# A change to a kernel

A Trainium2 kernel in raw Bass. Each change is traced through the code before it is run; then its result is given, and at the end why.

## The inputs

From the reference program:

~~~python
kernel_name = 'mk_gnn_ffn_d1_gnn_r16_d39c63'
~~~

The reference program's inputs, by name, type and shape:

~~~text
x: float32 [6250, 256]
src: int32 [100000]
dst: int32 [100000]
L0_gnn_W: float32 [256, 256]
L0_gnn_att_src: float32 [8, 32]
L0_gnn_att_dst: float32 [8, 32]
L0_gnn_bias: float32 [256]
L0_gnn_W_res: float32 [256, 256]
L0_gnn_ln1_g: float32 [256]
L0_gnn_ln1_b: float32 [256]
L0_gnn_ln2_g: float32 [256]
L0_gnn_ln2_b: float32 [256]
L0_gnn_ffn_w1: float32 [256, 1024]
L0_gnn_ffn_b1: float32 [1024]
L0_gnn_ffn_w2: float32 [1024, 256]
L0_gnn_ffn_b2: float32 [256]
L0_ffn_Wr: float32 [256, 8]
L0_ffn_br: float32 [8]
L0_ffn_ln_g: float32 [8, 256]
L0_ffn_ln_b: float32 [8, 256]
L0_ffn_W1: float32 [8, 256, 1024]
L0_ffn_b1: float32 [8, 1024]
L0_ffn_W2: float32 [8, 1024, 256]
L0_ffn_b2: float32 [8, 256]
~~~

## The kernel

This version passes the check below. Parts that the changes do not touch are left out, as marked.

~~~python
from contextlib import ExitStack
import concourse.bass as bass
from concourse import mybir
F32 = mybir.dt.float32
I32 = mybir.dt.int32
BF16 = mybir.dt.bfloat16
U32 = mybir.dt.uint32
F32R = mybir.dt.float32r
ALU = mybir.AluOpType
ACT = mybir.ActivationFunctionType
AX = mybir.AxisListType
P = 128
# ... lines 13 to 15 left out
def build(nc, x, src, dst, gW, att_src, att_dst, g_bias, gW_res, ln1_g, ln1_b, ln2_g, ln2_b,
          f_w1, f_b1, f_w2, f_b2, Wr, br, ln_g, ln_b, W1, b1, W2, b2, out):
    N, D = x.shape
    HEADS, HD = att_src.shape
    HID = f_w1.shape[1]
    E = Wr.shape[1]
    KC = D // P
    MC = HID // P
# ... lines 24 to 28 left out
    GS = 8
# ... lines 30 to 32 left out
    GT = 2 * GS
    HC = HD + 1
    AGG = HEADS * HC
    ROW = AGG + HEADS
# ... lines 37 to 40 left out
    CAP = -(-N // SLOT) * SLOT + SLOT
    XROW = D + 1 + E
    SQ = 32
    assert SLOT // SQ * KC * SQ == 2 * D
    NGB = 4
    ctx = ExitStack()
    with ctx:
        pe, dve, act, pool, sp = nc.tensor, nc.vector, nc.scalar, nc.gpsimd, nc.sync
        def sem(name):
            return ctx.enter_context(nc.semaphore(name))
# ... lines 51 to 70 left out
        PIECE = 512
        NPIECE = 2 * WSZ // PIECE
        split_w = dram("split_w", [E + 1, 2, 2, P, WSZ])
        bank = [ctx.enter_context(nc.psum_tensor(f"bank{i}", [P, 512], F32)) for i in range(8)]
        def keep(name, shape, dt=F32):
            return ctx.enter_context(nc.sbuf_tensor(name, shape, dt))
# ... lines 77 to 96 left out
        def sb1(name, shape, dt=F32):
            return early.enter_context(nc.sbuf_tensor(name, shape, dt))
        OH0 = NGB * GT * ROW
        OT0 = OH0 + 2 * GT * P
        edge_mem = sb1("edge_mem", [P, OT0 + 2 * GT * P])
        def part(offset, *shape):
            return cut(edge_mem, offset, *shape)
        def half_part(offset):
            return part(offset, GT * P // 2).bitcast(BF16).rearrange("p (t n) -> p t n", n=P)
        gath = [part(i * GT * ROW, GT, ROW) for i in range(NGB)]
        onehot = [part(OH0 + i * GT * P, GT, P) for i in range(2)]
        onehot16 = [half_part(OT0 + i * GT * P // 2) for i in range(2)]
        onehot_t = [half_part(OT0 + (2 + i) * GT * P // 2) for i in range(2)]
        o = 2 * GT * ROW
# ... lines 111 to 118 left out
        assert o + 3 * D <= OH0 and KC * P == D
        src_col = sb1("src_col", [P, NK * P, 2], I32)
        dst_col = sb1("dst_col", [P, NK * P, 2])
        last_col = sb1("last_col", [P, NK * P, 2])
        win_row = sb1("win_row", [1, NSTEP], I32)
        win_delta = sb1("win_delta", [1, NG, GS], I32)
        win_word = sb1("win_word", [1, NG], I32)
        g1 = sb1("g1", [P, 2, KC])
        node_sum = [[sb1(f"node_{name}{i}", shape) for name, shape in (("stats", [P, 4, 6]), ("mv", [P, 4, 2]), ("root", [P, 4]))]
                    for i in range(2)]
        Wres = sb1("Wres", [P, KC, D])
        bias_row = sb1("bias_row", [1, D])
        xn_in, res_out = [[sb1(f"{n}{i}", [P, D]) for i in range(2)] for n in ("xn_in", "res_out")]
# ... lines 132 to 140 left out
        assert PB0 + 1600 + 4 * NK * EB + 16 <= OT0 + 2 * GT * P
        src_f = rows_i[:, :, :].bitcast(F32)
        count = sb1("count", [P, 4 * 5])
        kf, tf, wf = count[:, 0:NK], count[:, NK:2 * NK], count[:, 2 * NK:3 * NK]
        kcol = sb1("kcol", [P, NK], I32)
        tk_i = sb1("tk_i", [P, NK], I32)
        iota_i = part(OT0 + 2 * GT * P - P, P).bitcast(I32)
        seg_new = [sb1(f"seg_new{i}", [HEADS * GS, EB]) for i in range(2)]
# ... lines 149 to 160 stand in the diff
        exponent = sb1("exponent", [P, GT + GS, HEADS])
        score, scale_arg = exponent[:, 0:GT, :], exponent[:, GT:GT + GS, :]
        piece_full = [sb1(f"piece_full{i}", [P, PIECE]) for i in range(2)]
        piece_hi, piece_lo = ([sb1(f"piece_{n}{i}", [P, PIECE], F32R) for i in range(2)] for n in ("hi", "lo"))
        early.close()
        SBUF_END = 229344
# ... lines 167 to 180 left out
        def sb2(name, shape, dt=F32):
            return middle.enter_context(nc.sbuf_tensor(name, shape, dt))
        BUF = GT * ROW
# ... lines 184 to 187 left out
        assert NG >= NGB and KC * HID * 2 <= BUF and 17 * D <= BUF and MC * 512 <= BUF
# ... lines 189 to 213 left out
        both = sb2("both", [P, 4, E], BF16)
# ... lines 215 to 222 left out
        def sb3(name, shape, dt=F32):
            return late.enter_context(nc.sbuf_tensor(name, shape, dt))
# ... lines 225 to 248 left out
        pool_const, dve_const, dve_step, act_step, pool_step = (
            sem(n) for n in ("pool_const", "dve_const", "dve_step", "act_step", "pool_step"))
# ... lines 251 to 264 left out
        gathered = [sem(f"gathered{i}") for i in range(NGB)]
        seg_loaded = [sem(f"seg_loaded{i}") for i in range(2)]
        oh_ready, oh_turned, oht_ready, oh_wide = sem("oh_ready"), sem("oh_turned"), sem("oht_ready"), sem("oh_wide")
        asrc_ready, asrc_turned = sem("asrc_ready"), sem("asrc_turned")
        scanned, masked = sem("scanned"), sem("masked")
        cand_turned, cand_high, cand_left, cand_middle, cand_split = (
            sem(n) for n in ("cand_turned", "cand_high", "cand_left", "cand_middle", "cand_split"))
        maxima_made, maxima_read = sem("maxima_made"), sem("maxima_read")
        scale_taken, parts_ready = sem("scale_taken"), sem("parts_ready")
        edge_vals, scored, weights_ready, weighted = sem("edge_vals"), sem("scored"), sem("weights_ready"), sem("weighted")
        summed, added = sem("summed"), sem("added")
        edge_setup = sem("edge_setup")
# ... lines 277 to 279 left out
        def nodes_sp():
# ... lines 281 to 283 left out
            for s, vec in enumerate((att_src, att_dst)):
                sp.dma_start(att[:, s, :], vec.rearrange("h d -> (h d)").unsqueeze(0).to_broadcast([P, D])).then_inc(const_loaded, 16)
# ... lines 286 to 328 left out
        def step(ins):
            ins.then_inc(dve_step, 1)
            dve_steps[0] += 1
            return dve_steps[0]
        def stats_of(srcs, which):
            stats, mv, _ = norm_bufs[which]
# ... lines 335 to 341 left out
            return dve.tensor_scalar(mv[:, 0:n, 1], mv[:, 0:n, 1], EPS, None, ALU.add)
        def normalize(j, to, xt, which):
            _, mv, rstd = norm_bufs[which]
            return dve.tensor_scalar(to, xt, mv[:, j, 0:1], rstd[:, j:j + 1], ALU.subtract, ALU.mult)
        def inverse_root(n, which):
            _, mv, rstd = norm_bufs[which]
            return pool.tensor_tensor(rstd[:, 0:n], mv[:, 0:n, 1], neg_half[:, 0:n], ALU.pow)
        def nodes_dve():
# ... lines 350 to 354 left out
            dve.memset(win[:, :, 0:AGG].rearrange("p w (h c) -> p w h c", c=HC)[:, :, :, HD:HC], 1.0).then_inc(win_set, 1)
# ... lines 356 to 372 left out
        def attention_columns():
            dve.wait_ge(const_loaded, 16 * n_const)
            for k in range(KC):
                for s in range(2):
# ... lines 377 to 379 left out
                    ins = dve.tensor_reduce(Wc[:, k, D + s * HEADS:D + (s + 1) * HEADS],
                                            att_tmp.rearrange("p (h d) -> p h d", d=HD), AX.X, ALU.add)
# ... lines 382 to 386 left out
        def node_stats(b):
            stats, mv, _ = node_sum[b % 2]
# ... lines 389 to 396 left out
            dve.tensor_scalar(mv[:, 0:n, 1], mv[:, 0:n, 1], 1.0 + EPS, EPS * EPS, ALU.mult, ALU.add).then_inc(stats_ready, 1)
        def node_norm(b):
            _, mv, root = node_sum[b % 2]
            dve.wait_ge(root_ready, b + 1)
            for j in range(tiles_of(b)):
                xt = xs[b % 3][:, j, :]
                ins = dve.tensor_scalar(xt, xt, mv[:, j, 0:1], root[:, j:j + 1], ALU.subtract, ALU.mult)
            ins.then_inc(normed, 1)
        def nodes_pool():
# ... lines 406 to 413 left out
            assert NS % 2 == 0
            pool.iota(slot_number[:, :].rearrange("o (i s) -> o i s", s=2), pattern=[[1, NS // 2], [NS // 2, 2]], base=0, channel_multiplier=0).then_inc(pool_const, 1)
            for i in range(NB + 2):
                if i < NB:
                    n = tiles_of(i)
                    _, mv, root = node_sum[i % 2]
# ... lines 420 to 424 left out
        def nodes_pe():
            pe.wait_ge(pool_const, 7)
            for i in range(NB + 2):
                if 1 <= i <= NB:
                    b = i - 1
                    pe.wait_ge(normed, b + 1)
                    for k in range(KC):
                        if b >= 1:
                            pe.wait_ge(xnT_ready, KC * (b - 1) + k + 1)
                        for j in range(tiles_of(b)):
                            ins = pe.transpose(bank[k][:, j * P:(j + 1) * P], xs[b % 3][:, j, k * P:(k + 1) * P], ident[:, :])
                        ins.then_inc(x_turned, 1)
                prep_pe(i)
                if i >= 2:
# ... lines 439 to 441 left out
                    for j in range(tiles_of(b)):
# ... lines 443 to 445 left out
                        for k in range(KC):
                            ins = pe.matmul(bank[2 + w % 3][:, 0:D + 2 * HEADS], xnT[b % 2][:, k, j * P:(j + 1) * P],
                                            Wc[:, k, :], start=(k == 0), stop=(k == KC - 1))
                        ins.then_inc(h_made, 1)
        def nodes_act():
            for i in range(NB + 2):
                if 1 <= i <= NB:
# ... lines 453 to 458 left out
                    for k in range(KC):
                        act.wait_ge(x_turned, KC * b + k + 1)
                        act.activation(xnT[b % 2][:, k, 0:n * P], bank[k][:, 0:n * P], ACT.Identity,
                                       scale=g1[:, 0, k:k + 1], bias=g1[:, 1, k:k + 1]).then_inc(xnT_ready, 1)
                if i >= 2:
                    b = i - 2
                    act.wait_ge(win_set, 2)
                    for j in range(tiles_of(b)):
                        w = 4 * b + j
                        act.wait_ge(h_made, w + 1)
                        act.copy(win[:, w, 0:AGG].rearrange("p (h c) -> p h c", c=HC)[:, :, 0:HD],
                                 bank[2 + w % 3][:, 0:D].rearrange("p (h d) -> p h d", d=HD))
                        act.copy(win[:, w, AGG:WROW], bank[2 + w % 3][:, D:D + 2 * HEADS]).then_inc(h_kept, 1)
        dst_rows = dst.rearrange("(b e) -> b e", e=EB)
        src_rows = src.rearrange("(b e) -> b e", e=EB)
        COLS = (7, 8, 10)
        GATHER_AT = (3, 4)
        assert NK * P <= 512
# ... lines 477 to 487 left out
        def prep_pool(i):
# ... lines 489 to 491 left out
            if i in GATHER_AT:
                pool.wait_ge(steps_located, 1)
                half = -(-NK // 2)
                for c in (range(half), range(half, NK))[GATHER_AT.index(i)]:
                    at = bass.IndirectOffsetOnAxis(ap=tk_i[:, c:c + 1], axis=0)
                    pool.indirect_dma_start(rows_i[:, c, :], None, dst_rows, at).then_inc(rows_gathered, 16)
                    pool.indirect_dma_start(rows_s[:, c, :].bitcast(I32), None, src_rows, at).then_inc(rows_gathered, 16)
        def prep_pe(i):
            if i == 0:
                pe.wait_ge(firsts_ready, 1)
                pe.wait_ge(pool_const, 7)
                pe.matmul(bank[7][:, 0:NEB], ones[0:1, :], first_w[0:1, :], start=True, stop=True).then_inc(firsts_spread, 1)
            if i == 4:
                pe.wait_ge(steps_located, 2)
                for c in range(NK):
                    ins = pe.matmul(bank[7][0:1, c * P:(c + 1) * P], wf[:, c:c + 1], ident[:, :], start=True, stop=True)
                ins.then_inc(win_spread, 1)
            if i in COLS:
# ... lines 510 to 513 left out
                at = COLS.index(i)
                for j in range(2):
                    if at >= 1:
                        pe.wait_ge(cols_copied, 2 * (at - 1) + j + 1)
                    for c in range(NK):
                        source = (src_f[:, c, j * P:(j + 1) * P], rows_d[:, c, 1 + j * P:1 + (j + 1) * P],
                                  rows_n[:, c, j * P:(j + 1) * P])[at]
                        ins = pe.transpose(bank[5 + j][:, c * P:(c + 1) * P], source, ident[:, :])
                    ins.then_inc(cols_turned, 1)
        def prep_dve(i):
            if i == 0:
# ... lines 525 to 532 left out
                dve.tensor_tensor(first_w[0:1, :], first_w[0:1, :], iota_b[0:1, 0:NEB], ALU.add).then_inc(firsts_ready, 1)
            if i in COUNT_AT:
# ... lines 535 to 539 left out
                for c in (range(half), range(half, NK))[COUNT_AT.index(i)]:
                    t = step(dve.tensor_scalar(le, bank[7][:, 0:NEB], kf[:, c:c + 1], None, ALU.is_le))
                    dve.wait_ge(dve_step, t)
                    t = step(dve.tensor_reduce(tf[:, c:c + 1], le, AX.X, ALU.add))
                    dve.wait_ge(dve_step, t)
            if i == COUNT_AT[1]:
                t = step(dve.tensor_scalar(tf, tf, -1.0, None, ALU.add))
                dve.wait_ge(dve_step, t)
                dve.tensor_copy(tk_i[:, :], tf).then_inc(steps_located, 1)
                t = step(dve.tensor_tensor(wf, kf, tf, ALU.subtract))
# ... lines 550 to 552 left out
            if i == 9:
                wr = win_row[:, :].rearrange("o (g k) -> o g k", k=GS)
                dve.wait_ge(win_spread, 1)
                t = step(dve.tensor_copy(win_row[:, :], bank[7][0:1, 0:NSTEP]))
                dve.wait_ge(dve_step, t)
                t = step(dve.tensor_tensor(win_delta[:, :, 1:GS], wr[:, :, 1:GS], wr[:, :, 0:1].to_broadcast([1, NG, GS - 1]), ALU.subtract))
# ... lines 559 to 565 left out
            if i == 6:
# ... lines 567 to 569 left out
                for c in range(NK):
                    t = step(dve.tensor_scalar(rows_d[:, c, 1:EB + 1], rows_i[:, c, :], kf[:, c:c + 1], None, ALU.subtract))
# ... lines 572 to 577 left out
            if i in COLS:
                target = (src_col, dst_col, last_col)[COLS.index(i)]
                for j in range(2):
                    dve.wait_ge(cols_turned, 2 * COLS.index(i) + j + 1)
                    dve.tensor_copy(target[:, :, j], bank[5 + j][:, 0:NK * P]).then_inc(cols_copied, 1)
            if i == 9:
                dve.wait_ge(steps_stored, 16)
# ... lines 585 to 592 stand in the diff
        assert NT <= NG
        n_small = 1 + KC + 3 + 3 * E
        n_table = 16 * NB
        QUART = GT // 4
        LATE = [(3 * QUART + k, 3 * QUART + k + 1) for k in range(QUART)]
        PIECES_M = [(0, QUART), (QUART, 2 * QUART), (2 * QUART, 3 * QUART)] + LATE
# ... lines 599 to 609 left out
        def load_piece(i):
# ... lines 611 to 613 left out
            at, width = q // part * whole, min(columns, PIECE)
            if i >= 2:
                sp.wait_ge(piece_low, i - 1)
            sp.dma_start(piece_full[i % 2][:, :].rearrange("p (k c) -> p k c", k=whole),
                         W_pieces[which][e][:, at:at + whole, q % part * width:(q % part + 1) * width]).then_inc(piece_loaded[i % 2], 16)
# ... lines 619 to 628 left out
        def high_piece(i):
# ... lines 630 to 633 left out
            act.copy(piece_hi[i % 2][:, :], piece_full[i % 2][:, :]).then_inc(piece_high, 1)
# ... lines 635 to 639 left out
        def edges_pool():
            pool.wait_ge(table_written, n_table)
            pool.wait_ge(cols_copied, 2 * 3)
            for g in range(NG):
                if g == 2:
                    turned_all(pool)
                if g >= NGB:
                    pool.wait_ge(summed, GS * (g - NGB) + GS)
                for t in range(GT):
                    k = g * GS + t // 2
                    pool.indirect_dma_start(
                        gath[g % NGB][:, t, :], None, node_table,
                        bass.IndirectOffsetOnAxis(ap=src_col[:, k, t % 2:t % 2 + 1], axis=0)).then_inc(gathered[g % NGB], 16)
        def edges_sp():
            sp.dma_start(br_b[:, :], br.unsqueeze(0).to_broadcast([P, E])).then_inc(small_loaded, 16)
# ... lines 655 to 666 left out
            sp.dma_start(bias_row[:, :], g_bias.unsqueeze(0)).then_inc(res_consts, 16)
# ... lines 668 to 673 left out
            for g in range(NG):
# ... lines 675 to 681 left out
                sp.dma_start(seg_new[g % 2][:, :], step_new[r, :].unsqueeze(1).to_broadcast([GS, HEADS, EB])).then_inc(seg_loaded[g % 2], 16)
                sp.dma_start(seg_last[g % 2][:, :], step_last[r, :].unsqueeze(1).to_broadcast([GS, HEADS, EB])).then_inc(seg_loaded[g % 2], 16)
# ... lines 684 to 706 left out
        def keep_residual(w):
# ... lines 708 to 710 left out
            act.copy(res_out[w % 2][:, :], b_res).then_inc(res_kept, 1)
        def edges_act():
# ... lines 713 to 715 left out
            for g in range(-1, NG + 1):
                n = g + 1
                if n < NG:
                    o16 = onehot16[n % 2]
# ... lines 720 to 722 left out
                    for t in range(GT):
                        k = n * GS + t // 2
                        ins = act.activation(o16[:, t, :], iota16[:, :], ACT.Abs, scale=-1.0, bias=dst_col[:, k, t % 2:t % 2 + 1])
                    ins.then_inc(act_step, 1)
                    act.wait_ge(act_step, n + 1)
                    act.activation(o16, o16, ACT.Relu, scale=-1.0, bias=ones[:, 0:1]).then_inc(oh_ready, 1)
                    if n >= 2:
                        act.wait_ge(edge_vals, n - 1)
                    for q in range(2):
                        act.wait_ge(oh_turned, 2 * n + q + 1)
                        act.copy(onehot_t[n % 2][:, q * GT // 2:(q + 1) * GT // 2, :],
                                 bank[3 + q][:, :].bitcast(BF16).rearrange("p (t n) -> p t n", n=P)).then_inc(oht_ready, 1)
                    for i in pieces_of(n):
                        high_piece(i)
                    gb = gath[n % NGB].rearrange("p (k j) c -> p k j c", j=2)
                    act.wait_ge(gathered[n % NGB], 16 * GT * (n // NGB + 1))
                    if n >= 1:
                        act.wait_ge(asrc_turned, n)
                    act.copy(asrc[:, :, :, :], gb[:, :, :, AGG:ROW].rearrange("p k j h -> p j k h")).then_inc(asrc_ready, 1)
                if n < NG:
# ... lines 743 to 752 stand in the diff
                    if g >= 1:
                        act.wait_ge(weighted, NM * g)
                        act.wait_ge(added, GS * g)
# ... lines 756 to 762 stand in the diff
                    act.wait_ge(oh_ready, g + 1)
                    if g >= 2:
                        act.wait_ge(summed, GS * (g - 2) + GS)
                    act.copy(onehot[g % 2], onehot16[g % 2]).then_inc(oh_wide, 1)
        def edges_pe():
            pe.wait_ge(edge_setup, 1)
# ... lines 769 to 772 left out
            for g in range(-1, NG + 1):
# ... lines 774 to 777 left out
                if n < NG:
                    o16 = onehot16[n % 2]
                    pe.wait_ge(oh_ready, n + 1)
                    for q in range(2):
# ... lines 782 to 785 left out
                        turned = bank[3 + q][:, :].bitcast(BF16)
                        for j in range(GT // 2):
                            ins = pe.transpose(turned[:, j * P:(j + 1) * P], o16[:, q * GT // 2 + j, :], ident16[:, :])
                        ins.then_inc(oh_turned, 1)
                    pe.wait_ge(asrc_ready, n + 1)
                    if n >= 1:
                        pe.wait_ge(cand_left, n)
                    for j in range(2):
                        ins = pe.transpose(b_asrc[0:HEADS * GS, j * P:(j + 1) * P], asrc[:, j, :, :].rearrange("p k h -> p (k h)"), ident[:, :])
                    ins.then_inc(asrc_turned, 1)
                if 0 <= g < NG:
                    pe.wait_ge(parts_ready, g + 1)
                    pe.wait_ge(oht_ready, 2 * g + 2)
# ... lines 799 to 807 stand in the diff
                    for j in range(2):
                        ins = pe.transpose(b_cand[:, EB + j * 64:EB + (j + 1) * 64], seg_max[:, j * P:(j + 1) * P], ident[0:64, 0:64])
                    ins.then_inc(cand_turned, 1)
                if 0 <= g < NT:
                    residual_product(g)
                if n < NG:
                    pe.wait_ge(cand_split, n + 1)
                    if n >= 1:
                        pe.wait_ge(maxima_read, n)
                    if g >= 0:
# ... lines 818 to 826 stand in the diff
            pe.wait_ge(weighted, NM * g + piece_of(2 * k + 1) + 1)
            pe.wait_ge(oh_wide, g + 1)
            if at >= 3:
                pe.wait_ge(added, at - 2)
            for j in range(2):
                ins = pe.matmul(bank[5 + at % 3][:, 0:AGG], onehot[g % 2][:, 2 * k + j, :], gath[g % NGB][:, 2 * k + j, 0:AGG],
                                start=(j == 0), stop=(j == 1))
            ins.then_inc(summed, 1)
        def edges_dve():
            words = {}
            def window(g, k):
                if g not in words:
                    words[g] = dve.value_load(win_word[0:1, g:g + 1], min_val=0, max_val=(1 << 27) - 1)
                w = words[g] & 63
                if k:
# ... lines 842 to 854 stand in the diff
                        dve.wait_ge(dve_step, t)
                    t = step(dve.tensor_copy(old[:, k, :], win[:, w, AGG:WROW]))
                    yield
                    dve.wait_ge(dve_step, t)
                    t = step(dve.tensor_tensor(win[:, w, AGG:ROW], win[:, w, AGG:ROW], newm[:, k, :], ALU.max))
                    yield
# ... lines 861 to 863 left out
                step(dve.tensor_tensor(newm[:, :, :], newm[:, :, :], old[:, :, 0:HEADS], ALU.max))
                t = step(dve.tensor_copy(nodeval[:, :, 0:HEADS], old[:, :, HEADS:2 * HEADS]))
                yield
                dve.wait_ge(dve_step, t)
                for m in (newm[:, :, :], old[:, :, 0:HEADS]):
                    t = step(dve.tensor_tensor(m, m, nodeval[:, :, 0:HEADS], ALU.add))
                yield
                dve.wait_ge(dve_step, t)
                step(dve.scalar_tensor_tensor(nodeval[:, :, HEADS:2 * HEADS], newm[:, :, :], SLOPE, newm[:, :, :], ALU.mult, ALU.max))
# ... lines 873 to 898 stand in the diff
            for g in range(-1, NG + 1):
                n = g + 1
                if g >= 0:
                    small = node_chain(g) if g < NG else iter(())
                    next(small, None)
                    for k in range(GS if g >= 1 else 0):
                        p, at = g - 1, (g - 1) * GS + k
# ... lines 906 to 909 left out
                        acc = win[:, w, 0:AGG]
                        acc_h = acc.rearrange("p (h c) -> p h c", c=HC)
                        dve.wait_ge(weights_ready, p + 1)
                        if at:
                            dve.wait_ge(added, at)
                        t_scaled = step(dve.tensor_tensor(acc_h, acc_h, scale[:, k, :].unsqueeze(2).to_broadcast([P, HEADS, HC]), ALU.mult))
                        next(small, None)
                        dve.wait_ge(dve_step, t_scaled)
                        dve.wait_ge(summed, at + 1)
                        dve.tensor_tensor(acc, acc, bank[5 + at % 3][:, 0:AGG], ALU.add).then_inc(added, 1)
                        next(small, None)
                    for _ in small:
                        pass
                if n < NG:
                    for i in pieces_of(n):
                        low_piece(i)
                    dve.wait_ge(asrc_turned, n + 1)
                    dve.wait_ge(seg_loaded[n % 2], 32 * (n // 2 + 1))
                    if n >= 1:
                        dve.wait_ge(cand_turned, n)
                    dve.tensor_tensor_scan(seg_max[:, :], seg_new[n % 2][:, :], b_asrc[0:HEADS * GS, 0:EB], -BIG, ALU.add, ALU.max).then_inc(scanned, 1)
                    dve.wait_ge(scanned, n + 1)
# ... lines 932 to 939 stand in the diff
                    t = step(dve.tensor_tensor(score[:, :, :], gb[:, :, AGG:ROW], ev[:, :, 0:HEADS], ALU.add))
                    dve.wait_ge(dve_step, t)
                    t = step(dve.scalar_tensor_tensor(score[:, :, :], score[:, :, :], SLOPE, score[:, :, :], ALU.mult, ALU.max))
                    dve.wait_ge(dve_step, t)
                    dve.tensor_tensor(score[:, :, :], score[:, :, :], ev[:, :, HEADS:16], ALU.subtract).then_inc(scored, 1)
# ... lines 945 to 956 stand in the diff
        w1_loaded, w2_loaded, layer_vectors = sem("w1_loaded"), sem("w2_loaded"), sem("layer_vectors")
        layer_pool, layer_dve = sem("layer_pool"), sem("layer_dve")
        res_loaded, rows_loaded, x1_written, dispatched = (
            [sem(f"{n}{i}") for i in range(2)] for n in ("res_loaded", "rows_loaded", "x1_written", "dispatched"))
        tail2_cleared = sem("tail2_cleared")
        m_stats, m_root, m_scaled, z_stats, z_root, z_scaled = (
# ... lines 963 to 976 left out
        def z_bank(b, k):
            return bank[(4 if b < NB - 2 else 0) + k]
# ... lines 979 to 993 left out
        def low(eng, lo, full, hi):
            return eng.tensor_tensor(lo, full, hi.bitcast(F32), ALU.subtract)
# ... lines 996 to 1002 left out
        def layer_sp():
# ... lines 1004 to 1011 left out
            sp.dma_start(g2_row, ln2_g.unsqueeze(0).to_broadcast([P, D])).then_inc(layer_vectors, 16)
# ... lines 1013 to 1015 left out
            sp.wait_ge(added, GS * NG)
            sp.dma_start(cst, f_b2.unsqueeze(0).to_broadcast([P, D])).then_inc(layer_vectors, 16)
            sp.dma_start(ln2_b_row, ln2_b.unsqueeze(0).to_broadcast([P, D])).then_inc(layer_vectors, 16)
# ... lines 1019 to 1051 left out
        def layer_act():
            act.wait_ge(small_loaded, 16 * n_small)
            act.wait_ge(added, GS * NG)
# ... lines 1055 to 1078 left out
        def gelus(b, m):
# ... lines 1080 to 1085 left out
            src_ap = bank[HID_BANK[m % 3]][:, 0:n * P]
            act.activation(hid_full[m % 4][:, 0:n * P], src_ap, ACT.Gelu_apprx_tanh, bias=fb1[:, m:m + 1])
            act.activation(hid_hi[:, m, 0:n * P], src_ap, ACT.Gelu_apprx_tanh, bias=fb1[:, m:m + 1]).then_inc(hid_ready, 1)
        def norm_z(b, i):
            first_, end = z_parts(b)[i]
            act.wait_ge(z_scaled, z_part(b, i))
            act.wait_ge(x1_ready, tiles_before(b) + end)
            if b >= 1 and i == 0:
                act.wait_ge(z_turned, KC * b)
            for j in range(first_, end):
# ... lines 1096 to 1098 left out
        def copy_zT(b):
# ... lines 1100 to 1102 left out
            for k in range(KC):
                act.wait_ge(z_turned, KC * b + k + 1)
                act.copy(zT[:, k, 0:n * P], z_bank(b, k)[:, 0:n * P]).then_inc(zT_ready, 1)
        def scale_outT(b):
# ... lines 1107 to 1111 left out
            for k in range(KC):
                act.wait_ge(out_turned, KC * b + k + 1)
                for d in (outT_full[:, k, 0:n * P], out_hi[i][:, k, 0:n * P]):
                    ins = act.activation(d, bank[k][:, 0:n * P], ACT.Identity, scale=g2[:, 0, k:k + 1], bias=g2[:, 1, k:k + 1])
                ins.then_inc(outT_ready, 1)
        def norm_merged(b):
            _, _, rstd = norm_bufs[0]
# ... lines 1119 to 1129 left out
        def layer_pool_program():
            pool.wait_ge(added, GS * NG)
# ... lines 1132 to 1150 left out
        def z_inverse_root(b, i):
            first_, end = z_parts(b)[i]
            pool.wait_ge(z_stats, 2 * z_part(b, i))
            pool.tensor_tensor(z_rs[:, :, first_:end], z_arg[:, :, first_:end],
                               neg_half[:, 0:2 * (end - first_)].rearrange("p (s t) -> p s t", s=2), ALU.pow).then_inc(z_root, 1)
# ... lines 1156 to 1166 left out
        def layer_pe():
            pe.wait_ge(small_loaded, 16 * n_small)
            pe.wait_ge(added, GS * NG)
# ... lines 1170 to 1188 left out
        def hid_product(b, m):
            n, at = batch_tiles(b), MC * b + m
# ... lines 1191 to 1194 left out
            prev = at - 3 if m >= 3 else MC * (b - 1) + max(q for q in range(MC) if q % 3 == m % 3)
            if prev >= 0:
                pe.wait_ge(hid_ready, prev + 1)
            for k in range(KC):
                ins = split_product(bank[bk][:, 0:n * P], [w[:, k, m * P:(m + 1) * P] for w in (fw1_hi, fw1_lo)],
                                    [a[b % 2][:, k, 0:n * P] for a in (out_hi, out_lo)], k == 0, k == KC - 1)
            ins.then_inc(hid_made, 1)
        def out_product(b, j):
            w, o_ = tiles_before(b) + j, bank[4 + j % 2][:, 0:D]
# ... lines 1204 to 1211 left out
            for m in range(MC):
                if j == 0:
                    pe.wait_ge(hid_low, MC * b + m + 1)
                ins = split_product(o_, [h[:, m, j * P:(j + 1) * P] for h in (hid_hi, hid_lo)],
                                    [w_[:, m, :] for w_ in (fw2_hi, fw2_lo)], m == 0, m == MC - 1)
            ins.then_inc(ff_made, 1)
        def turn_out(b):
            pe.wait_ge(merged, b + 1)
            for k in range(KC):
                if b >= 1:
                    pe.wait_ge(outT_ready, KC * (b - 1) + k + 1)
                for j in range(batch_tiles(b)):
                    ins = pe.transpose(bank[k][:, j * P:(j + 1) * P], rows[b % 4][:, j, k * P:(k + 1) * P], ident[:, :])
# ... lines 1225 to 1258 left out
        def layer_dve_program():
            dve.wait_ge(small_loaded, 16 * n_small)
            dve.wait_ge(added, GS * NG)
# ... lines 1262 to 1264 left out
            def row_stats(b, which, first_, end):
                stats, mv, _ = norm_bufs[which]
# ... lines 1267 to 1273 left out
            def merge(b):
# ... lines 1275 to 1284 left out
                dve.tensor_tensor(r[:, 0:n, :], r[:, 0:n, :], res_in[i][:, 0:n, :], ALU.add).then_inc(res_used, 1)
# ... lines 1286 to 1290 left out
                dve.tensor_scalar(var, var, EPS, None, ALU.add).then_inc(m_stats, 1)
                yield
            def merge_scale(b):
                _, mv, rstd = norm_bufs[0]
# ... lines 1295 to 1297 left out
            def z_statistics(b, i):
                first_, end = z_parts(b)[i]
                dve.wait_ge(x1_ready, tiles_before(b) + end)
# ... lines 1301 to 1303 left out
                dve.tensor_scalar(z_arg[:, 0, first_:end], var, EPS, None, ALU.add).then_inc(z_stats, 1)
                dve.tensor_scalar(z_arg[:, 1, first_:end], var, 1.0 + EPS, EPS * EPS, ALU.mult, ALU.add).then_inc(z_stats, 1)
            def z_scale(b, i):
                first_, end = z_parts(b)[i]
# ... lines 1308 to 1311 left out
            def base(b):
# ... lines 1313 to 1319 left out
                dve.tensor_tensor(r, r, x_in[i][:, 0:n, :], ALU.add).then_inc(base_ready, 1)
# ... lines 1321 to 1327 left out
            def add_ff(b, j):
# ... lines 1329 to 1333 left out
                dve.tensor_tensor(r, r, bank[4 + j % 2][:, 0:D], ALU.add).then_inc(x1_ready, 1)
            def gates_shift(b):
# ... lines 1336 to 1338 left out
                dve.tensor_tensor(p, bank[6][:, 0:n * E].rearrange("p (t e) -> p t e", e=E),
                                  br_b[:, :].unsqueeze(1).to_broadcast([P, n, E]), ALU.add).then_inc(logits_read, 1)
                dve.wait_ge(logits_read, b + 1)
                v(dve.tensor_reduce(tok[:, 0, 0:n], p, AX.X, ALU.max))
                dve.tensor_tensor(p, p, tok[:, 0, 0:n].unsqueeze(2).to_broadcast([P, n, E]), ALU.subtract).then_inc(probs_shifted, 1)
# ... lines 1344 to 1356 left out
            def gates_rows(b):
# ... lines 1358 to 1366 left out
                dve.tensor_tensor(both[:, 0:n, :], s2[:, :, 0, :], s2[:, :, 1, :], ALU.add).then_inc(both_ready, 1)
# ... lines 1368 to 1372 left out
                dve.tensor_copy(win[:, w0:w0 + n, D:D + 1].bitcast(I32), ids[:, w0:w0 + n].unsqueeze(2)).then_inc(gated, 1)
                dve.wait_ge(gated, b + 1)
            def places(b):
# ... lines 1376 to 1380 left out
                dve.tensor_tensor(filled[:, :], filled[:, :], bank[6][:, 4 * E:5 * E], ALU.add).then_inc(places_read, 1)
# ... lines 1382 to 1473 left out
        def experts_sp():
            sp.wait_ge(slots_ready, 1)
            for e in range(1, E, 2):
                at = sp.value_load(fill_at[0:1, e:e + 1], min_val=0, max_val=E * CAP)
                sp.dma_start(expert_rows[bass.ds(at, SLOT), :].rearrange("(p i) c -> p i c", i=2), filling[:, :, :]).then_inc(filled_sp, 16)
# ... lines 1479 to 1509 left out
            for j in range(NS + 3):
# ... lines 1511 to 1520 left out
                if j == 0:
                    sp.dma_start(b2_b, b2.rearrange("e d -> (e d)").unsqueeze(0).to_broadcast([P, E * D]).rearrange("p (e d) -> p e d", d=D)).then_inc(b2_loaded, 16)
# ... lines 1523 to 1527 left out
        def experts_dve():
# ... lines 1529 to 1560 left out
            def take(j):
# ... lines 1562 to 1572 left out
                dve.tensor_copy(slot_gate[:, j % NTB, :].unsqueeze(2), xmeta[j % 3][:, :, bass.ds(e + 1, 1)]).then_inc(tok_taken, 1)
# ... lines 1574 to 1585 left out
            def result(j):
                if j == 0:
                    dve.wait_ge(b2_loaded, 16)
                for t in range(2):
# ... lines 1590 to 1593 left out
                    dve.tensor_tensor(y, bank[5 + t][:, 0:D], b2_b[:, expert[j], :], ALU.add).then_inc(y_read, 1)
# ... lines 1595 to 1609 left out
        def experts_act():
            act.wait_ge(slots_ready, 1)
            for e in range(0, E, 2):
                at = act.value_load(fill_at[0:1, e:e + 1], min_val=0, max_val=E * CAP)
                act.dma_start(expert_rows[bass.ds(at, SLOT), :].rearrange("(p i) c -> p i c", i=2), filling[:, :, :]).then_inc(filled_act, 16)
# ... lines 1615 to 1628 left out
            for j in range(NS + 2):
                jt, jf = j - 1, j - 2
                for m in range(MC):
                    if 0 <= jf < NS:
                        at = (MC // 2) * jf + m // 2
                        act.wait_ge(ehid_made, MC * jf + m + 1)
                        if at >= 2 and m % 2 == 0:
                            act.wait_ge(ehid_low_done, at - 1)
# ... lines 1637 to 1643 left out
        def experts_pool():
            layer_ended(pool)
            for js in range(NS):
# ... lines 1647 to 1649 left out
                for t in range(2):
                    pool.indirect_dma_start(
                        out, bass.IndirectOffsetOnAxis(ap=slot_tok[:, js % NTB, t:t + 1], axis=0), yout[js % 3][:, t, :], None,
                        compute_op=ALU.add).then_inc(slot_added, 16)
        def experts_pe():
            layer_ended(pe)
            for j in range(NS + 3):
                jf, js = j - 2, j - 3
                if 0 <= jf < NS:
# ... lines 1659 to 1661 left out
                    for m in range(MC):
                        at = MC * jf + m
                        if at >= 4:
                            pe.wait_ge(gelu_done, at - 3)
# ... lines 1666 to 1732 left out
~~~

## The check

Each version is built for the chip and then run in the instruction-level simulator with its race detector on. The run must end, and the outputs must be finite and agree with the reference within bounds. A version can fail by a data race, a semaphore race, a deadlock, NaN or inf, wrong values, a read of memory that it has not written, or a refusal by the build. The simulator fills memory that was never written with NaN and refuses most reads of bytes that still belong to an earlier tile. The race detector takes semaphore waits and drains, with what follows from them, as order. Queue order serves between TensorE's matmuls and transposes, except in the row-tile case below; on another engine it does not order a compute instruction's write after an earlier compute instruction's read, whatever the distance. It also counts as data races, when nothing orders them, two engines on one PSUM bank and 32-partition quadrant, reads included; two matmuls from different row tiles of one tiling mode into one bank and quadrant; and two Pool instructions in which different Q7 cores both read or both write the same 16 partitions, the cores being counted from each operand's start partition. A wait on an engine's compute instruction covers its earlier compute instructions. Most reads of SBUF or PSUM bytes last written under another tensor's name are refused, padding included.

## Change 1, to the kernel above

~~~diff
--- before.py
+++ after.py
@@ -149,12 +149,14 @@
         seg_last = [sb1(f"seg_last{i}", [HEADS * GS, EB]) for i in range(2)]
         seg_max = sb1("seg_max", [HEADS * GS, EB])
         asrc = sb1("asrc", [P, 2, GS, HEADS])
-        cand = sb1("cand", [P, 3, 2, GS, HEADS + 1], BF16)
+        cand = sb1("cand", [P, 2, GS, 3, HEADS + 1], BF16)
         cand_rest = sb1("cand_rest", [P, 2, GS, HEADS])
         old = sb1("old", [P, GS, 2 * HEADS])
         newm = sb1("newm", [P, GS, HEADS])
         nodeval = sb1("nodeval", [P, GS, 2 * HEADS])
-        parts = sb1("parts", [P, 3, GS, 2 * HEADS], BF16)
+        parts = sb1("parts", [P, GS, 3, 2 * HEADS], BF16)
+        edge_sum = sb1("edge_sum", [P, GT, 2 * HEADS])
+        max_sum = sb1("max_sum", [P, GS, HEADS + 1])
         rest = sb1("rest", [P, GS, 2 * HEADS])
         shift0 = sb1("shift0", [P, GS, HEADS])
         absent = sb1("absent", [P, GS])
@@ -585,8 +587,15 @@
                 for c in range(NK):
                     ins = dve.tensor_tensor(rows_n[:, c, :], rows_d[:, c, 1:EB + 1], rows_d[:, c, 2:EB + 2], ALU.not_equal)
                 ins.then_inc(last_ready, 1)
-        b_asrc, b_cand, b_edge = bank[0], bank[0], bank[1]
-        b_ms = bank[1][:, 16 * GT:16 * GT + 9 * GS]
+        b_asrc, b_cand = bank[0], bank[0]
+        EW, MW = 3 * 2 * HEADS, 3 * (HEADS + 1)
+        E_CUT = 512 // EW
+        edge_banks = ((bank[1], 0, 0, E_CUT), (bank[2], (GT + GS) * HEADS, E_CUT, GT))
+        assert (GT + GS) * HEADS + (GT - E_CUT) * EW <= 512 and AGG + GS * MW <= 512
+        b_ms = bank[5][:, AGG:AGG + GS * MW]
+        def edge_bank(t):
+            b, o_, first_, _ = edge_banks[0 if t < E_CUT else 1]
+            return b[:, o_ + (t - first_) * EW:o_ + (t - first_ + 1) * EW]
         b_exp = bank[2][:, 0:(GT + GS) * HEADS].rearrange("p (t h) -> p t h", h=HEADS)
         wgt, scale = b_exp[:, 0:GT, :], b_exp[:, GT:GT + GS, :]
         b_res = bank[3][:, 0:D]
@@ -743,10 +752,10 @@
                     values = b_cand[:, EB:EB + P].rearrange("p (j k h) -> p j k h", j=2, k=GS)
                     if n >= 1:
                         act.wait_ge(maxima_made, n)
-                    act.copy(cand[:, 0, :, :, HEADS:HEADS + 1],
+                    act.copy(cand[:, :, :, 0, HEADS:HEADS + 1],
                              last_col[:, n * GS:(n + 1) * GS, :].rearrange("p k j -> p j k").unsqueeze(3))
                     act.wait_ge(cand_turned, n + 1)
-                    act.copy(cand[:, 0, :, :, 0:HEADS], values).then_inc(cand_high, 1)
+                    act.copy(cand[:, :, :, 0, 0:HEADS], values).then_inc(cand_high, 1)
                 if 0 <= g < NG:
                     act.wait_ge(scale_taken, g + 1)
                     act.wait_ge(scored, g + 1)
@@ -756,7 +765,7 @@
                     act.activation(b_exp, exponent[:, :, :], ACT.Exp).then_inc(weights_ready, 1)
                 if n < NG:
                     act.wait_ge(cand_left, n + 1)
-                    act.copy(cand[:, 1, :, :, 0:HEADS], cand_rest[:, :, :, :]).then_inc(cand_middle, 1)
+                    act.copy(cand[:, :, :, 1, 0:HEADS], cand_rest[:, :, :, :]).then_inc(cand_middle, 1)
                 if 0 <= g < NT:
                     keep_residual(g)
                 if 0 <= g < NG:
@@ -799,9 +808,8 @@
                     if g >= 1:
                         pe.wait_ge(scored, g)
                     for t in range(GT):
-                        for i in range(3):
-                            ins = pe.matmul(b_edge[:, t * 16:(t + 1) * 16], onehot_t[g % 2][:, t, :], parts[:, i, t // 2, :],
-                                            start=(i == 0), stop=(i == 2))
+                        ins = pe.matmul(edge_bank(t), onehot_t[g % 2][:, t, :], parts[:, t // 2, :, :].rearrange("p i c -> p (i c)"),
+                                        start=True, stop=True)
                     ins.then_inc(edge_vals, 1)
                 if n < NG:
                     pe.wait_ge(masked, n + 1)
@@ -818,9 +826,8 @@
                         pe.wait_ge(scored, g + 1)
                     for k in range(GS):
                         for j in range(2):
-                            for i in range(3):
-                                ins = pe.matmul(b_ms[:, k * 9:(k + 1) * 9], o16[:, 2 * k + j, :], cand[:, i, j, k, :],
-                                                start=(i == j == 0), stop=(j == 1 and i == 2))
+                            ins = pe.matmul(b_ms[:, k * MW:(k + 1) * MW], o16[:, 2 * k + j, :],
+                                            cand[:, j, k, :, :].rearrange("p i c -> p (i c)"), start=(j == 0), stop=(j == 1))
                     ins.then_inc(maxima_made, 1)
         def sum_step(g, k):
             at = g * GS + k
@@ -842,13 +849,15 @@
                     w = w + ((words[g] >> (3 + 3 * k)) & 7)
                 return nc.s_assert_within(w, 0, WIN - 1, skip_runtime_bounds_check_because="a step's window is at most WIN - 1")
             def node_chain(g):
-                ms = b_ms[:, 0:9 * GS].rearrange("p (k c) -> p k c", c=9)
+                ms = max_sum[:, :, :]
                 window(g, 0)
                 dve.wait_ge(maxima_made, g + 1)
+                dve.tensor_reduce(ms, b_ms.rearrange("p (k i c) -> p k c i", i=3, c=HEADS + 1), AX.X, ALU.add).then_inc(maxima_read, 1)
+                dve.wait_ge(maxima_read, g + 1)
                 t = step(dve.tensor_scalar(absent[:, :], ms[:, :, HEADS], BIG, -BIG, ALU.mult, ALU.add))
                 dve.wait_ge(dve_step, t)
-                dve.tensor_tensor(newm[:, :, :], ms[:, :, 0:HEADS], absent[:, :].unsqueeze(2).to_broadcast([P, GS, HEADS]), ALU.add).then_inc(maxima_read, 1)
-                dve.wait_ge(maxima_read, g + 1)
+                t = step(dve.tensor_tensor(newm[:, :, :], ms[:, :, 0:HEADS], absent[:, :].unsqueeze(2).to_broadcast([P, GS, HEADS]), ALU.add))
+                dve.wait_ge(dve_step, t)
                 for k in range(GS):
                     w = window(g, k)
                     if k:
@@ -873,26 +882,26 @@
                 t = step(dve.scalar_tensor_tensor(shift0[:, :, :], old[:, :, 0:HEADS], SLOPE, old[:, :, 0:HEADS], ALU.mult, ALU.max))
                 yield
                 dve.wait_ge(dve_step, t)
-                t = step(dve.tensor_copy(parts[:, 0, :, :], nodeval[:, :, :]))
+                t = step(dve.tensor_copy(parts[:, :, 0, :], nodeval[:, :, :]))
                 if g >= 1:
                     dve.wait_ge(weights_ready, g)
                 dve.tensor_tensor(scale_arg, shift0[:, :, :], nodeval[:, :, HEADS:2 * HEADS], ALU.subtract).then_inc(scale_taken, 1)
                 yield
                 dve.wait_ge(dve_step, t)
-                t = step(dve.tensor_tensor(rest[:, :, :], nodeval[:, :, :], parts[:, 0, :, :], ALU.subtract))
+                t = step(dve.tensor_tensor(rest[:, :, :], nodeval[:, :, :], parts[:, :, 0, :], ALU.subtract))
                 yield
                 dve.wait_ge(dve_step, t)
-                t = step(dve.tensor_copy(parts[:, 1, :, :], rest[:, :, :]))
+                t = step(dve.tensor_copy(parts[:, :, 1, :], rest[:, :, :]))
                 yield
                 dve.wait_ge(dve_step, t)
-                dve.tensor_tensor(parts[:, 2, :, :], rest[:, :, :], parts[:, 1, :, :], ALU.subtract).then_inc(parts_ready, 1)
+                dve.tensor_tensor(parts[:, :, 2, :], rest[:, :, :], parts[:, :, 1, :], ALU.subtract).then_inc(parts_ready, 1)
             def messages(g, m):
                 first_, end = PIECES_M[m]
                 r = slice(first_, end)
                 rows_ = gath[g % NGB][:, r, 0:AGG].rearrange("p t (h c) -> p t h c", c=HC)
                 dve.wait_ge(weights_ready, g + 1)
                 dve.tensor_tensor(rows_, rows_, wgt[:, r, :].unsqueeze(3).to_broadcast([P, end - first_, HEADS, HC]), ALU.mult).then_inc(weighted, 1)
-            dve.memset(cand[:, 1:3, :, :, HEADS:HEADS + 1], 0.0).then_inc(edge_setup, 1)
+            dve.memset(cand[:, :, :, 1:3, HEADS:HEADS + 1], 0.0).then_inc(edge_setup, 1)
             dve.wait_ge(table_written, n_table)
             dve.wait_ge(steps_stored, 32)
             dve.wait_ge(dve_step, dve_steps[0])
@@ -932,8 +941,12 @@
                     dve.tensor_tensor(seg_max[:, :], seg_max[:, :], seg_last[n % 2][:, :], ALU.mult).then_inc(masked, 1)
                 if 0 <= g < NG:
                     gb = gath[g % NGB]
-                    ev = b_edge[:, 0:16 * GT].rearrange("p (t c) -> p t c", c=16)
+                    ev = edge_sum[:, :, :]
                     dve.wait_ge(edge_vals, g + 1)
+                    for b, o_, first_, end in edge_banks:
+                        t = step(dve.tensor_reduce(ev[:, first_:end, :], b[:, o_:o_ + (end - first_) * EW].rearrange(
+                            "p (t i c) -> p t c i", i=3, c=2 * HEADS), AX.X, ALU.add))
+                    dve.wait_ge(dve_step, t)
                     dve.wait_ge(gathered[g % NGB], 16 * GT * (g // NGB + 1))
                     if g >= 1:
                         dve.wait_ge(weights_ready, g)
@@ -945,12 +958,12 @@
                 if n < NG:
                     values = b_cand[:, EB:EB + P].rearrange("p (j k h) -> p j k h", j=2, k=GS)
                     dve.wait_ge(cand_high, n + 1)
-                    dve.tensor_tensor(cand_rest[:, :, :, :], values, cand[:, 0, :, :, 0:HEADS], ALU.subtract).then_inc(cand_left, 1)
+                    dve.tensor_tensor(cand_rest[:, :, :, :], values, cand[:, :, :, 0, 0:HEADS], ALU.subtract).then_inc(cand_left, 1)
                 if 0 <= g < NG:
                     messages(g, 0)
                 if n < NG:
                     dve.wait_ge(cand_middle, n + 1)
-                    dve.tensor_tensor(cand[:, 2, :, :, 0:HEADS], cand_rest[:, :, :, :], cand[:, 1, :, :, 0:HEADS], ALU.subtract).then_inc(cand_split, 1)
+                    dve.tensor_tensor(cand[:, :, :, 2, 0:HEADS], cand_rest[:, :, :, :], cand[:, :, :, 1, 0:HEADS], ALU.subtract).then_inc(cand_split, 1)
                 if 0 <= g < NG:
                     messages(g, 1)
                     messages(g, 2)
~~~

### Trace

1. Hunks in order.
 - SBUF declarations: `cand` becomes [P,2,GS,3,HEADS+1] and `parts` [P,GS,3,2*HEADS]; `edge_sum` and `max_sum` are new.
 - PSUM map: `b_ms` moves from bank 1 to `bank[5][:, AGG:AGG + GS * MW]`; edge values spread over bank 1 and the rest of bank 2.
 - ACT `cand` copies: re-indexed only.
 - PE edge matmuls: one per t instead of three, into banks 1 and 2, counted by `edge_vals`.
 - PE maxima matmuls: two per k instead of six, into bank 5, counted by `maxima_made`.
 - `node_chain`: a reduce of `b_ms` into `max_sum` now carries `maxima_read`; the `newm` add carries `dve_step`.
 - `parts` writes and the `cand` memset: re-indexed.
 - Edge-value reads: two reduces into `edge_sum`.
 - `cand_rest` and `cand` low part: re-indexed.

2. Sizes. The old `16 * GT` and 9-wide rows give HEADS=8, GS=8, GT=16. The pair of transposes at `j * P` up to EB gives EB=256. SLOT//32·KC·32=2D with D=KC·128 gives SLOT=256. The node phase's banks k and 2+w%3 fit KC=2, D=256, so AGG=264 and ROW=272. EW=48, MW=27, E_CUT=10. Bank 1 holds 10·48=480 columns. Bank 2 holds 192 for `b_exp` plus 6·48=288, total 480. Bank 5 holds 264 plus 216=480. Both asserts hold, and no matmul output crosses a bank.

3. Operands. `parts[:, t // 2, :, :]` flattened is 48 contiguous bf16, and `cand[:, j, k]` is 27 contiguous bf16; both are SBUF moving operands. The reduces read fp32 PSUM with one PSUM input and write fp32 SBUF over views of three free dims (k,c,i or t,c,i), the innermost strided by 9 or 16. Adding three bf16 parts after the matmul gives the sum that PSUM accumulation gave, up to fp32 rounding. Values survive the relayout.

4. First writers. `cand[..., 0, 0:9]` is written by the two ACT copies, `[..., 1, 0:8]` by ACT, `[..., 2, 0:8]` by DVE, and the ninth column of i=1,2 by the memset counted in `edge_setup`. All 27 columns are covered. `parts` gets i=0,1,2 before `parts_ready`. `edge_sum` is filled for t 0..9 and 10..15, then `dve.wait_ge(dve_step, t)` covers both reduces. `max_sum` is filled and `maxima_read` is waited for before `absent`. New SBUF is 1024+288 bytes per partition; the declarations left out prevent a total.

5. Does bank 2 collide: PE edge matmuls against `wgt` and `scale` reads and the Exp? PE for group g waits `parts_ready` g+1. DVE raises that at the end of `node_chain(g)`. The chain has 16 yields from its k loop and six after it; the interleaving takes 1+16 in the printed lines and four more in lines left out, so `for _ in small` finishes it after the last `scale` read of group g-1. Pieces of `messages` for g-1 must be issued before the adds that need their sums, so they also precede. The Exp of g waits `scored` g+1, behind the `edge_sum` reduces, which wait `edge_vals`. At g=0 the ACT node copies precede `oht_ready` on ACT, and PE waits for 2 of it. Bank 2 closes on `parts_ready` and `scored`.

6. Bank 1: the previous reduces on group g-1 precede `scored` g, which PE waits for before its edge matmuls. Closed by `pe.wait_ge(scored, g)`. `edge_sum` reuse is ordered too: DVE's wait on `edge_vals` for the next group follows PE's wait on `scored`.

7. Bank 5 has other users: `bank[5 + at % 3][:, 0:AGG]` in `sum_step`, read by DVE in the `acc` add. First direction: can the maxima matmuls of n=g+1 overlap DVE's reads of earlier sums? PE waits `cand_split` n+1 and, for g>=0, `scored` g+1; in iteration g both come on DVE after all adds of p=g-1. Ordered. The `start=True` clears of bank 5 by `sum_step` or the maxima do not cut a group, because each pair of matmuls is issued without a break.

8. Other direction: can a `sum_step` write bank 5 while DVE reduces `b_ms`? The call site is in lines left out, but its place is confined. DVE waits `summed` for all eight steps of p=g-1 before `node_chain(g)` ends and raises `parts_ready`, and PE waits `parts_ready` g+1 before the edge matmuls of iteration g. The printed tail of the iteration ends with `maxima_made`. So the sums of g-1 are issued early in iteration g, after the maxima of n=g, which closed iteration g-1.

9. Hand run at g=1. The end of PE iteration 0 writes the maxima of n=1 into bank 5, columns 264..479, and raises `maxima_made` to 2. PE iteration 1 then runs `sum_step(0, 0)`: at=0, bank 5+0=5, columns 0..263, all 128 partitions. Its waits are `weighted` >= piece_of(1)+1=1, raised by `messages(0, 0)` in DVE iteration 0; `oh_wide` >= 1, raised by ACT after the Exp of group 0; and no `added` wait, since at<3. DVE iteration 1 begins with `node_chain(1)`: `dve.wait_ge(maxima_made, 2)`, then `dve.tensor_reduce(ms, b_ms...)` over bank 5, raising `maxima_read` to 2.

10. Does any wait put that matmul after the reduce? The body of `sum_step` is printed whole and names only `weighted`, `oh_wide` and `added`. The `weighted` and `oh_wide` values come from DVE and ACT work of iteration 0, before the reduce. PE's printed wait on `maxima_read` is before the maxima of the next n, later than these sums. The transposes of n=2 that may stand nearby wait `oh_ready`, `asrc_ready` and `cand_left` 2, none behind `node_chain(1)`. So printed code orders nothing.

11. Later groups: group 1 starts at at=8, bank 7; at=9 uses bank 5 and waits `added` 7, met by the previous group's adds, so it also precedes any order with the reduce. In every group one of the first three steps uses bank 5, and each needs at most `added` 8g. Only k>=3 needs an add of the current iteration, which follows the reduce. Earlier, with `b_ms` in bank 1, its next PE writer waited `parts_ready`, behind the read; the sums used banks 5 to 7 and never met it.

12. Columns 0..263 and 264..479 are disjoint, but the Trainium skill's PSUM page says collisions go by bank and quadrant whatever the bytes, so the disjoint columns do not save it; PE and DVE touch the same bank on the same quadrants unordered. The check counts this as a data race.

13. Weighing: values, layouts, bank 2 and first writes hold. The certain-looking fault is bank 5, first met between `sum_step(0, 0)` and the `b_ms` reduce of group 1. Only an unseen wait at the hidden call site could alter it. The forecast is a PSUM bank conflict reported as a data race.

Verdict before the run: it fails with a data race (chance of passing: 5 in 100).

### Result

The version failed with a data race.

~~~text
PsumBankConflict: PSUM bank conflict (core 0): PE WRITE(bank5) and the earlier DVE READ(bank5) both use PSUM bank 5, partitions 0-31, and nothing orders them: the earlier instruction is DVE instruction #279 and engine PE is only synchronized with DVE instructions through #276.
Prior Instruction I-16867 : DVE TensorReduce wait:S[maxima_made]>=2 out=[dt.float32@max_sum_set:[[72, 128], [1, 72]]] in=[dt.float32@bank5_set+264:[[512, 128], [27, 8], [1, 9], [9, 3]]] op=AluOpType.add axis=AxisListType.X  update:S[maxima_read]++1
Current Instruction I-38367 :  PE Matmult wait:S[oh_wide]>=1 out=[dt.float32@bank5_set:[[512, 128], [1, 264]]] in=[dt.float32@edge_mem_set:[[25600, 128], [1, 264]], dt.float32@edge_mem_set+17408:[[25600, 128], [1, 128]]] start_tensor_calc=True stop_tensor_calc=False tile_size=(128, 128) tile_position=(0, 0) 
~~~

## Trying a fix

Steps 9 to 12 found this fault. The prior instruction is the `b_ms` reduce of `node_chain(1)`, with `maxima_made` >= 2 and offset 264; the current one is `sum_step(0, 0)` writing `bank5`, behind `oh_wide` >= 1. `sum_step(g, k)` lacks a wait on `maxima_read` of group g+1.

~~~diff
--- before.py
+++ after.py
@@ -834,4 +834,5 @@
             pe.wait_ge(weighted, NM * g + piece_of(2 * k + 1) + 1)
             pe.wait_ge(oh_wide, g + 1)
+            pe.wait_ge(maxima_read, min(g + 2, NG))
             if at >= 3:
                 pe.wait_ge(added, at - 2)
~~~

The reduce of group g+1 brings `maxima_read` to g+2, so every sum of group g now follows it; `NG` caps the last group. The reduce needs only `maxima_made` g+2, which PE raised before these sums, as the reported race itself shows for group 0, so no cycle is expected. The reverse direction holds through `scored`. No space is added. What remains is a hidden second fault after group 1 or an unusual left-out call site. Chance of passing: 90 in 100.

The patched version passed the check.

The run bears out that the missing order was the fault and that the wait builds and causes no deadlock; the patched version was not run on a chip. The patch cures the fault and keeps the whole change. It gives up overlap between a group's first sums and the next reduce, also for sums in banks 6 and 7, so by the printed code a wait only where `at % 3 == 0` would be enough; that was not run. The place of the `sum_step` call rests on left-out lines.

## Why change 1 failed

The deciding rule comes from the check and the Trainium skill's PSUM page: two engines whose accesses to one bank and quadrant nothing orders can collide even at disjoint columns. In the passing kernel `b_ms` was in bank 1, whose next PE writer waited `parts_ready`, raised after the read. By the PSUM page a chip overlapping the two would raise `PSUM_COLLISION`, and the read would mostly return wrong data; that was not run.

The trace in hindsight. Steps 9 and 10 decided it and hold. Step 8 placed the `sum_step` call by inference, its call site being left out; the message shows the matmul unordered with the reduce, so no hidden wait saves it. The operand shapes printed in the message (step 27 over 8, row 72, row 25600) bear out step 2's HEADS, MW and AGG. The patched version keeps the second edge bank in bank 2 and the rotation over banks 5 to 7, so its pass also rests on the order that steps 5 and 7 found there.

To carry over. When a change moves a buffer into the spare columns of a PSUM bank, list every other user of that bank, rotated ones included, and find what orders each access, read or write, against every access by another engine to the same bank and 32-partition quadrant; disjoint columns do not keep them apart.
